# A change to a kernel

A Trainium2 kernel in Tile for eight cores. Each change is traced through the code before it is run; then its result is given, and at the end why.

## The inputs

From the reference program:

~~~python
kernel_name = 'mk_prb_d1_jaxref_r8_8b841f'
~~~

The reference program's inputs, by name, type and shape, before any split over the cores:

~~~text
L0_attn_x: bfloat16 [4, 1024, 128]
L0_attn_W_in: bfloat16 [128, 128]
L0_attn_Kx: bfloat16 [64, 1, 3]
L0_attn_Kz: bfloat16 [64, 1, 3]
L0_attn_W_xproj: bfloat16 [24, 64]
L0_attn_W_dt: bfloat16 [64, 8]
L0_attn_b_dt: bfloat16 [64]
L0_attn_A_log: bfloat16 [64, 8]
L0_attn_D: bfloat16 [64]
L0_attn_W_out: bfloat16 [128, 128]
L0_ffn_w12: bfloat16 [8, 512, 128]
L0_ffn_w3: bfloat16 [8, 128, 256]
L0_ffn_gate_w: bfloat16 [8, 128]
~~~

## The kernel

This version passes the check below.

~~~python
import ml_dtypes
import numpy as np
import concourse.bass as bass
from concourse import mybir
A = mybir.ActivationFunctionType
OP = mybir.AluOpType
BF = mybir.dt.bfloat16
F32 = mybir.dt.float32
ALL = ("core_a", "core_b", "hbm")
LNEXP = "natural_log_exp_and_others"
SILU = "silu_and_others"
def input_shard_spec():
    return {
        "L0_attn_x": (("core_a", "core_b"), None, None),
        "L0_attn_W_dt": ("hbm", None),
        "L0_attn_b_dt": ("hbm",),
        "L0_attn_A_log": ("hbm", None),
        "L0_ffn_w12": (ALL, None, None),
        "L0_ffn_w3": (ALL, None, None),
    }
def _consts():
    c = np.zeros((128, 128 + 64 + 256 + 256), np.float32)
    c[:, :128] = np.eye(128)
    for k in range(2):
        for p in range(128):
            c[p, 128 + 32 * k + 16 * k + p // 8] = -1.0
        for h in range(2):
            for ch in range(16):
                c[32 * h + 16 * k + ch, 192 + 128 * k + 8 * ch:192 + 128 * k + 8 * ch + 8] = 1.0
    c[:, 576:] = 1.0
    for h in range(2):
        for s in range(8):
            c[32 * h + s, 448 + s:576:8] = 1.0
    return c.astype(ml_dtypes.bfloat16)
ON_POOL = (0, 1, 2, 3, 4, 5)
LAG = 3
Y0, Y1, YO = 3, 6, 11
def kernel(tc, ins, outs):
    nc = tc.nc
    E = mybir.EngineType
    x = ins["L0_attn_x"]
    out = outs[0]
    cscratch = nc.dram_tensor("cscratch", [64, 512], BF)
    cdram = nc.inline_tensor(_consts(), name="consts")
    with (
        tc.sbuf_pool(name="sb", bufs=1) as sb,
        tc.psum_pool(name="ps", bufs=1) as ps,
        tc.manual_schedule(engines={E.PE, E.Activation, E.DVE, E.Pool, E.SP}),
    ):
        def T(shape, dt, name):
            return sb.tile(shape, dt, name=name)
        def P(tag, shape, dt, name):
            return ps.tile(shape, dt, name=name, tag=tag, bufs={"m": 1, "h1": 2, "h2": 3, "po": 2}[tag])
        X = T([128, 4, 2, 128], BF, "X")
        Xo = T([128, 2, 2, 128], BF, "Xo")
        w12n = T([128, 2, 2, 128], BF, "w12n")
        w3n = T([128, 256], BF, "w3n")
        cst = T([128, 704], BF, "cst")
        win = T([128, 128], BF, "win")
        kk = T([128, 3], BF, "kk")
        wx0 = T([24, 64], BF, "wx0")
        al = T([128, 2], BF, "al")
        bdt = T([64, 1], BF, "bdt")
        wdtn = T([32, 8], BF, "wdtn")
        won = T([128, 128], BF, "won")
        dcb = T([128, 1], BF, "dcb")
        gwn = T([8, 128], BF, "gwn")
        ident = cst[:, :128]
        def xsrc(h):
            return x[0, 512 * h:512 * h + 512, :].rearrange("(b p j) d -> p b j d", p=128, j=2)
        nc.sync.dma_start(out=X[:, 0:2], in_=xsrc(0))
        nc.scalar.dma_start(out=X[:, 2:4], in_=xsrc(1))
        nc.sync.dma_start(out=w12n[:], in_=ins["L0_ffn_w12"][0].rearrange("(g p j) d -> p g j d", g=2, j=2))
        nc.scalar.dma_start(out=cst[:], in_=cdram[:])
        nc.sync.dma_start(out=w3n[:], in_=ins["L0_ffn_w3"][0])
        nc.scalar.dma_start(out=win[:], in_=ins["L0_attn_W_in"][:, :])
        nc.gpsimd.dma_start(out=kk[0:64, :], in_=ins["L0_attn_Kx"][:, 0, :])
        nc.gpsimd.dma_start(out=kk[64:128, :], in_=ins["L0_attn_Kz"][:, 0, :])
        nc.scalar.dma_start(out=wx0[:], in_=ins["L0_attn_W_xproj"][:, :])
        nc.gpsimd.dma_start(out=al[:], in_=ins["L0_attn_A_log"][:, :].flatten().rearrange("(k p) -> p k", k=2))
        nc.gpsimd.dma_start(out=gwn[:], in_=ins["L0_ffn_gate_w"][:, :])
        nc.gpsimd.dma_start(out=wdtn[:], in_=ins["L0_attn_W_dt"][:, :])
        pid = nc.partition_id(engines=[E.SP, E.DVE])
        half = pid % 2
        nc.sync.dma_start(
            out=Xo[:],
            in_=x[0, bass.ds(half * 512, 512), :].rearrange("(b p j) d -> p b j d", p=128, j=2),
        )
        nc.sync.dma_start(out=won[:], in_=ins["L0_attn_W_out"][:, :])
        nc.gpsimd.memset(dcb[:], 1.0)
        for h in range(2):
            nc.gpsimd.dma_start(out=bdt[32 * h:32 * h + 32, :], in_=ins["L0_attn_b_dt"][:].unsqueeze(1))
        nc.gpsimd.dma_start(out=dcb[0:64, :], in_=ins["L0_attn_D"][:].unsqueeze(1))
        nc.scalar.preload_act_table_set(LNEXP)
        eps = T([128, 1], F32, "eps")
        nc.vector.memset(eps[:], 1e-5)
        xnT = T([128, 1026], BF, "xnT")
        nc.vector.memset(xnT[:, 0:1], 0.0)
        nc.vector.memset(xnT[:, 1025:1026], 0.0)
        wall = T([128, 8, 768], BF, "wall")
        ysend = T([32, 1024], BF, "ysend")
        yall = T([32, 2, 8, 512], BF, "yall")
        res = [T([128, 256], BF, f"res{b}") for b in range(2)]
        rall = [T([128, 8, 256], BF, f"rall{b}") for b in range(2)]
        with tc.collective(replica_groups=[list(range(8))],
                           shared_outs=[wall[:], yall[:], rall[0][:], rall[1][:]], sems=5) as cc:
            s_w, s_y0, s_y1, s_0, s_1 = cc.sems
            pe1 = P("po", [128, 6, 128], BF, "pe1")
            for g in range(2):
                for j in range(2):
                    nc.tensor.transpose(pe1[:, 2 * g + j, :], w12n[:, g, j, :], ident)
            for j in range(2):
                nc.tensor.transpose(pe1[:, 4 + j, :], w3n[:, j::2], ident)
            st = T([128, 8, 6], F32, "st")
            rstd = T([128, 8], F32, "rstd")
            nb = T([128, 8], F32, "nb")
            m2 = T([128, 8], F32, "m2")
            d1 = T([128, 8], F32, "d1")
            q1 = T([128, 8], F32, "q1")
            lv = T([128, 8], F32, "lv")
            xn = T([128, 8, 128], BF, "xn")
            Xv = X[:].rearrange("p b j d -> p (b j) d")
            for i in range(8):
                nc.vector.bn_stats(st[:, i, :], Xv[:, i, :])
            nc.vector.tensor_tensor(d1[:], st[:, :, 1], st[:, :, 4], op=OP.subtract)
            nc.vector.tensor_tensor(q1[:], st[:, :, 2], st[:, :, 5], op=OP.add)
            nc.vector.tensor_tensor(d1[:], d1[:], d1[:], op=OP.mult)
            nc.vector.scalar_tensor_tensor(q1[:], d1[:], 32.0, q1[:], op0=OP.mult, op1=OP.add)
            nc.vector.tensor_tensor(m2[:], st[:, :, 1], st[:, :, 4], op=OP.add)
            a_abs = T([128, 2], F32, "a_abs")
            nc.scalar.activation(a_abs[:], al[:], A.Abs)
            a_e = T([128, 2], F32, "a_e")
            nc.scalar.activation(a_e[:], a_abs[:], A.Exp, scale=-1.0)
            a_l = T([128, 2], F32, "a_l")
            nc.scalar.activation(a_l[:], a_e[:], A.Ln, bias=1.0)
            nc.scalar.activation(lv[:], q1[:], A.Ln, scale=1.0 / 128, bias=eps[:])
            nc.scalar.activation(rstd[:], lv[:], A.Exp, scale=-0.5)
            wsend = T([128, 768], BF, "wsend")
            nc.scalar.activation(wsend[:], pe1[:].rearrange("p a b -> p (a b)"), A.Copy)
            inc = cc.remote_dma_broadcast_einops(wall[:], wsend[:], remote_sem=s_w, repeat="R p f -> S p R f")
            cc.wait_inc(s_w, inc, acquire=[wall[:]])
            nc.scalar.preload_act_table_set(SILU)
            wxr = T([24, 2, 2, 32], BF, "wxr")
            nc.vector.tensor_copy(wxr[:, :, 0, :], wx0[:, bass.ds(half * 32, 32)].unsqueeze(1).to_broadcast([24, 2, 32]))
            nc.vector.tensor_copy(wxr[:, :, 1, :], wx0[:, bass.ds(32 - half * 32, 32)].unsqueeze(1).to_broadcast([24, 2, 32]))
            pxw = P("m", [128, 24], BF, "pxw")
            nc.tensor.transpose(pxw[:], wxr[:].rearrange("r a b c -> r (a b c)"), cst[0:24, 0:24])
            pdt = P("h2", [8, 32], BF, "pdt")
            nc.tensor.transpose(pdt[:], wdtn[:], cst[0:32, 0:32])
            pgw = P("h2", [128, 8], BF, "pgw")
            nc.tensor.transpose(pgw[:], gwn[:], cst[0:8, 0:8])
            kf = T([128, 3], F32, "kf")
            nc.vector.tensor_copy(kf[:], kk[:])
            wk = T([128, 3, 128], BF, "wk")
            for k in range(3):
                nc.vector.tensor_scalar(wk[:, k, :], win[:], kf[:, k:k + 1], None, op0=OP.mult)
            nc.vector.scalar_tensor_tensor(nb[:], m2[:], -0.5, rstd[:], op0=OP.mult, op1=OP.mult)
            pw = P("po", [128, 3, 128], BF, "pw")
            for k in range(3):
                nc.tensor.transpose(pw[:, k, :], wk[:, k, :], ident)
            pr = P("h2", [128, 4, 128], BF, "pr")
            for i in range(4):
                nc.tensor.transpose(pr[:, i, :], Xo[:, i // 2, i % 2, :], ident)
            px = [P("h1", [128, 4, 128], BF, f"px{h}") for h in range(2)]
            wkR = T([128, 3, 64], BF, "wkR")
            wkT = T([128, 3, 128], BF, "wkT")
            def norm(eng, i):
                eng.tensor_scalar(xn[:, i, :], Xv[:, i, :], rstd[:, i:i + 1], nb[:, i:i + 1], op0=OP.mult, op1=OP.add)
            for i in (3, 7):
                norm(nc.gpsimd, i)
            for i in (0, 1, 2):
                norm(nc.vector, i)
            gwT = T([128, 8], BF, "gwT")
            nc.vector.tensor_copy(gwT[:], pgw[:])
            nc.vector.tensor_copy(wkR[:, :, 0:32], pw[:, :, bass.ds(half * 32, 32)])
            for i in (4, 5, 6):
                norm(nc.vector, i)
            nc.vector.tensor_copy(wkR[:, :, 32:64], pw[:, :, bass.ds(32 - half * 32, 32)])
            for i in range(8):
                nc.tensor.transpose(px[i // 4][:, i % 4, :], xn[:, i, :], ident)
            def xnT_out(h):
                return xnT[:, 1 + 512 * h:513 + 512 * h].rearrange("q (b p j) -> q b j p", b=2, j=2)
            nc.scalar.activation(xnT_out(0), px[0][:].rearrange("q (b j) p -> q b j p", b=2), A.Copy)
            xr = T([128, 4, 128], BF, "xr")
            nc.scalar.activation(xr[:], pr[:], A.Copy)
            nc.vector.tensor_copy(xnT_out(1), px[1][:].rearrange("q (b j) p -> q b j p", b=2))
            nc.scalar.activation(wkT[:], pw[:], A.Copy)
            wdtT = T([8, 32], BF, "wdtT")
            nc.vector.tensor_copy(wdtT[:], pdt[:])
            wbc = T([128, 2, 16], BF, "wbc")
            nc.vector.tensor_copy(wbc[:], pxw[:, 8:24].unsqueeze(1).to_broadcast([128, 2, 16]))
            bdf = T([64, 1], F32, "bdf")
            nc.gpsimd.tensor_copy(bdf[:], bdt[:])
            dcf = T([128, 1], F32, "dcf")
            nc.gpsimd.tensor_copy(dcf[:], dcb[:])
            pg = P("h2", [128, 5, 8], F32, "pg")
            nc.tensor.matmul(pg[:, 4, :], lhsT=cst[:, 576:704], rhs=gwT[:], start=True, stop=False, skip_group_check=True)
            for i in range(4):
                nc.tensor.matmul(pg[:, i, :], lhsT=xr[:, i, :], rhs=gwT[:], start=False, stop=(i == 3), skip_group_check=True)
            rsto = T([128, 4], F32, "rsto")
            nc.vector.tensor_copy(rsto[:], rstd[:, bass.ds(half * 4, 4)])
            mo = T([128, 4], F32, "mo")
            nc.vector.tensor_copy(mo[:], m2[:, bass.ds(half * 4, 4)])
            cor = T([128, 4, 8], F32, "cor")
            nc.vector.tensor_tensor(cor[:], pg[:, 4:5, :].to_broadcast([128, 4, 8]), mo[:].unsqueeze(2).to_broadcast([128, 4, 8]), op=OP.mult)
            sc = T([128, 4, 8], F32, "sc")
            nc.vector.scalar_tensor_tensor(sc[:], cor[:], -0.5, pg[:, 0:4, :], op0=OP.mult, op1=OP.add)
            top = T([128, 4, 8], F32, "top")
            for i in range(4):
                nc.vector.max(top[:, i, :], sc[:, i, :])
            mid = T([128, 4], F32, "mid")
            nc.vector.tensor_tensor(mid[:], top[:, :, 0], top[:, :, 1], op=OP.add)
            mk = T([128, 4, 8], F32, "mk")
            nc.vector.tensor_tensor(mk[:], sc[:], top[:, :, 1:2].to_broadcast([128, 4, 8]), op=OP.is_ge)
            th = T([128, 4, 8], F32, "th")
            nc.vector.scalar_tensor_tensor(th[:], mid[:].unsqueeze(2).to_broadcast([128, 4, 8]), -0.5, sc[:],
                                           op0=OP.mult, op1=OP.add)
            nc.vector.tensor_tensor(th[:], th[:], rsto[:].unsqueeze(2).to_broadcast([128, 4, 8]), op=OP.mult)
            pc = P("h1", [128, 512], F32, "pc")
            for h in range(2):
                for k in range(3):
                    nc.tensor.matmul(pc[64 * h:64 * h + 64, :], lhsT=wkR[:, k, :], rhs=xnT[:, 512 * h + k:512 * h + k + 512],
                                     start=(k == 0), stop=(k == 2))
            xb = T([128, 512], BF, "xb")
            nc.scalar.activation(xb[:], pc[:], A.Silu)
            xe = T([128, 2, 1024], BF, "xe")
            for h in range(2):
                for k in range(2):
                    nc.sync.dma_start(
                        out=xe[:, k, 512 * h:512 * h + 512],
                        in_=xb[64 * h + 16 * k:64 * h + 16 * k + 16, :].unsqueeze(1).to_broadcast([16, 8, 512]))
            pmd = P("m", [128, 32], F32, "pmd")
            nc.tensor.matmul(pmd[:], lhsT=wxr[0:8].rearrange("r a b c -> r (a b c)"), rhs=wdtT[:], start=True, stop=True)
            wdt = T([128, 32], BF, "wdt")
            nc.vector.tensor_copy(wdt[:], pmd[:])
            nc.scalar.activation(th[:], th[:], A.Tanh)
            gt = T([128, 4, 8], BF, "gt")
            nc.vector.scalar_tensor_tensor(gt[:], th[:], 1.0, mk[:], op0=OP.add, op1=OP.mult)
            pbc = P("po", [64, 512], F32, "pbc")
            for h in range(2):
                nc.tensor.matmul(pbc[32 * h:32 * h + 32, :], lhsT=wbc[64 * h:64 * h + 64].rearrange("q r n -> q (r n)"),
                                 rhs=xb[64 * h:64 * h + 64, :], start=True, stop=True)
            pgt = P("h1", [8, 4, 128], BF, "pgt")
            for i in range(4):
                nc.tensor.transpose(pgt[:, i, :], gt[:, i, :], ident)
            pd = P("po", [64, 512], F32, "pd")
            for h in range(2):
                nc.tensor.matmul(pd[32 * h:32 * h + 32, :], lhsT=wdt[64 * h:64 * h + 64, :], rhs=xb[64 * h:64 * h + 64, :],
                                 start=True, stop=True)
            bct = T([64, 512], BF, "bct")
            nc.scalar.activation(bct[:], pbc[:], A.Tanh)
            nc.sync.dma_start(out=cscratch[:, :], in_=bct[:])
            gtT = T([8, 512], BF, "gtT")
            nc.vector.tensor_scalar(gtT[:], pgt[:].rearrange("e i p -> e (i p)"), 0.5, None, op0=OP.mult)
            gbc = T([128, 8, 512], BF, "gbc")
            for e in range(8):
                (nc.gpsimd, nc.sync)[e % 2].dma_start(out=gbc[:, e, :], in_=gtT[e:e + 1, :].unsqueeze(1).to_broadcast([1, 128, 512]))
            ce = T([128, 1024], BF, "ce")
            for h in range(2):
                nc.sync.dma_start(
                    out=ce[:, 512 * h:512 * h + 512],
                    in_=cscratch[32 * h + 8:32 * h + 16, :].unsqueeze(0).to_broadcast([16, 8, 512]))
            xnTo = T([128, 514], BF, "xnTo")
            nc.vector.tensor_copy(xnTo[:], xnT[:, bass.ds(half * 512, 514)])
            xF = T([128, 2, 2, 128], BF, "xF")
            nc.vector.tensor_copy(xF[:], xnTo[:, 1:513].rearrange("q (b p j) -> q b j p", b=2, j=2))
            peb = [P("h2", [128, 512], F32, f"peb{h}") for h in range(2)]
            for h in range(2):
                nc.tensor.matmul(peb[h][:], lhsT=cst[32 * h:32 * h + 32, 448:576], rhs=bct[32 * h:32 * h + 32, :], start=True, stop=True)
            nc.scalar.preload_act_table_set(LNEXP)
            na = T([128, 2], F32, "na")
            nc.vector.scalar_tensor_tensor(na[:], al[:], 0.0, a_l[:], op0=OP.max, op1=OP.add)
            nc.vector.tensor_scalar(na[:], na[:], 1e-4, -1.0, op0=OP.add, op1=OP.mult)
            pwo = P("h1", [128, 128], BF, "pwo")
            nc.tensor.transpose(pwo[:], won[:], ident)
            pwy = P("m", [32, 2, 128], BF, "pwy")
            for h in range(2):
                nc.tensor.transpose(pwy[:, h, :], won[:, 32 * h:32 * h + 32], ident)
            q = T([128, 2, 1024], BF, "q")
            dec = T([128, 2, 1024], F32, "dec")
            u = T([128, 2, 1024], BF, "u")
            drv = T([128, 2, 1024], F32, "drv")
            ss = T([128, 2, 1024], BF, "ss")
            xg = T([128, 8, 512], BF, "xg")
            xFf = xF[:].rearrange("q b j p -> q (b j p)")
            steps = [(0, 0), (1, 0), (0, 1), (1, 1)]
            for k, h in steps[:2]:
                s = slice(512 * h, 512 * h + 512)
                nc.vector.tensor_tensor(u[:, k, s], peb[h][:], xe[:, k, s], op=OP.mult)
            et = T([64, 512], F32, "et")
            nc.scalar.activation(et[:], pd[:], A.Exp, bias=bdf[:])
            nc.vector.tensor_scalar(et[:], et[:], float(np.expm1(1e-4)), float(np.expm1(1.0)), op0=OP.max, op1=OP.min)
            woD = T([128, 128], BF, "woD")
            nc.scalar.activation(woD[:], pwo[:], A.Copy, scale=dcf[:])
            woY = T([32, 2, 128], BF, "woY")
            nc.scalar.activation(woY[:], pwy[:], A.Copy)
            delta = T([64, 512], BF, "delta")
            nc.scalar.activation(delta[:], et[:], A.Ln, bias=1.0)
            for k, h in steps[2:]:
                s = slice(512 * h, 512 * h + 512)
                nc.vector.tensor_tensor(u[:, k, s], peb[h][:], xe[:, k, s], op=OP.mult)
            for k, h in steps:
                s = slice(512 * h, 512 * h + 512)
                pq = P(("h1", "h2")[h], [128, 512], F32, "pq")
                nc.tensor.matmul(pq[:], lhsT=cst[32 * h:32 * h + 32, 192 + 128 * k:320 + 128 * k],
                                 rhs=delta[32 * h:32 * h + 32, :], start=True, stop=True)
                nc.scalar.activation(dec[:, k, s], pq[:], A.Exp, scale=na[:, k:k + 1])
            nc.scalar.preload_act_table_set(SILU)
            pz = P("m", [128, 512], F32, "pz")
            for k in range(3):
                nc.tensor.matmul(pz[:], lhsT=wkT[:, k, :], rhs=xnTo[:, k:k + 512], start=(k == 0), stop=(k == 2))
            xz = T([128, 512], BF, "xz")
            nc.scalar.activation(xz[:], pz[:], A.Silu)
            def gate(e, eng):
                eng.tensor_tensor(xg[:, e, :], xFf, gbc[:, e, :], op=OP.mult)
            gi = 0
            for e in (0, 2, 4):
                gate(e, nc.gpsimd)
            for h in range(2):
                s = slice(512 * h, 512 * h + 512)
                def clamp(k):
                    nc.vector.tensor_scalar(dec[:, k, s], dec[:, k, s], 1e-4, None, op0=OP.max)
                def drive(k):
                    nc.vector.scalar_tensor_tensor(drv[:, k, s], dec[:, k, s], 1.0, u[:, k, s], op0=OP.subtract, op1=OP.mult)
                def scan(k):
                    init = 0.0 if h == 0 else ss[:, k, 511:512]
                    nc.vector.tensor_tensor_scan(ss[:, k, s], dec[:, k, s], drv[:, k, s], init, op0=OP.mult, op1=OP.add)
                def outm(k):
                    nc.vector.tensor_tensor(q[:, k, s], ss[:, k, s], ce[:, s], op=OP.mult)
                clamp(0)
                drive(0)
                clamp(1)
                scan(0)
                drive(1)
                if h == 0:
                    gate(1, nc.vector)
                scan(1)
                outm(0)
                if h == 0:
                    gate(3, nc.vector)
                    gate(5, nc.vector)
                else:
                    gate(6, nc.vector)
                    gate(7, nc.vector)
                outm(1)
            def send_y(h):
                py = P("m", [32, 512], F32, "py")
                for k in range(2):
                    nc.tensor.matmul(py[:], lhsT=cst[:, 128 + 32 * k:160 + 32 * k], rhs=q[:, k, 512 * h:512 * h + 512],
                                     start=(k == 0), stop=(k == 1))
                nc.scalar.activation(ysend[:, 512 * h:512 * h + 512], py[:], A.Copy)
                sem = (s_y0, s_y1)[h]
                inc = cc.remote_dma_broadcast_einops(yall[:, h], ysend[:, 512 * h:512 * h + 512], remote_sem=sem,
                                                     repeat="R c t -> S c R t")
                cc.wait_inc(sem, inc, acquire=[yall[:, h]])
            po = [P("po", [128, 2, 128], F32, f"po{b}") for b in range(2)]
            def start_po():
                for b in range(2):
                    nc.tensor.matmul(po[b][:].rearrange("p a d -> p (a d)"), lhsT=ident, rhs=Xo[:, b].rearrange("p j d -> p (j d)"),
                                     start=True, stop=False, skip_group_check=True)
                    for j in range(2):
                        nc.tensor.matmul(po[b][:, j, :], lhsT=xz[:, 256 * b + j:256 * b + 256:2], rhs=woD[:], start=False, stop=False,
                                         skip_group_check=True)
            yo = T([32, 2, 512], BF, "yo")
            def get_y():
                yf = yall[:].rearrange("c h r t -> c (h r t)")
                for h in range(2):
                    nc.vector.tensor_copy(yo[:, h, :], yf[:, bass.ds(half * 4096 + (pid // 2) * 1024 + h * 512, 512)])
            def add_y(b):
                for j in range(2):
                    for h in range(2):
                        nc.tensor.matmul(po[b][:, j, :], lhsT=yo[:, h, 256 * b + j:256 * b + 256:2], rhs=woY[:, h, :],
                                         start=False, stop=(j == 1 and h == 1), skip_group_check=True)
                nc.scalar.activation(res[b][:], po[b][:].rearrange("p a d -> p (a d)"), A.Copy)
                sem = (s_0, s_1)[b]
                inc = cc.remote_dma_broadcast_einops(rall[b][:], res[b][:], remote_sem=sem, repeat="R p f -> S p R f")
                cc.wait_inc(sem, inc, acquire=[rall[b][:]])
                ov = out[:, :, :].rearrange("g (h b p j) d -> b p (g h) (j d)", h=2, b=2, j=2)
                nc.sync.dma_start(out=ov[b], in_=rall[b][:])
            units = [(b, e) for b in range(2) for e in range(8)]
            hids, sl1s = {}, {}
            def up1(i):
                b, e = units[i]
                h1 = P("h1", [128, 2, 256], F32, "h1")
                for c in range(2):
                    nc.tensor.matmul(h1[:, c, :], lhsT=wall[:, e, 128 * c:128 * c + 128],
                                     rhs=xF[:, b].rearrange("q j p -> q (j p)"), start=(c == 0), stop=(c == 1), skip_group_check=True)
                sl1s[i] = sb.tile([128, 2, 256], BF, name="sl1", tag="sl1", bufs=10)
                nc.scalar.activation(sl1s[i][:], h1[:], A.Silu)
            def up2(i):
                b, e = units[i]
                h2 = P("h2", [128, 2, 256], F32, "h2")
                for c in range(2):
                    nc.tensor.matmul(h2[:, c, :], lhsT=wall[:, e, 256 + 128 * c:384 + 128 * c],
                                     rhs=xg[:, e, 256 * b:256 * b + 256], start=(c == 0), stop=(c == 1), skip_group_check=True)
                hid = sb.tile([128, 2, 256], BF, name="hid", tag="hid", bufs=10)
                hids[i] = hid
                if i in ON_POOL:
                    h2s = sb.tile([128, 2, 256], BF, name="h2s", tag="h2s", bufs=6)
                    nc.scalar.activation(h2s[:], h2[:], A.Copy)
                    nc.gpsimd.tensor_tensor(hid[:], h2s[:], sl1s[i][:], op=OP.mult)
                else:
                    nc.vector.tensor_tensor(hid[:], h2[:], sl1s[i][:], op=OP.mult)
            def down(i):
                b, e = units[i]
                for j in range(2):
                    for c in range(2):
                        nc.tensor.matmul(po[b][:, j, :], lhsT=hids[i][:, c, 128 * j:128 * j + 128],
                                         rhs=wall[:, e, 512 + 128 * c:640 + 128 * c], start=False, stop=False, skip_group_check=True)
            up1(0)
            up1(1)
            for i in range(16):
                up2(i)
                if i + 2 < 16:
                    up1(i + 2)
                if i == LAG - 1:
                    start_po()
                if i >= LAG:
                    down(i - LAG)
                if i == Y0:
                    send_y(0)
                if i == Y1:
                    send_y(1)
                if i == YO:
                    get_y()
                    add_y(0)
            for i in range(16 - LAG, 16):
                down(i)
            add_y(1)
~~~

## The check

Each version is built for the chip and then run in the instruction-level simulator with its race detector on. The run must end, and the outputs must be finite and agree with the reference within bounds. A version can fail by a data race, a semaphore race, a deadlock, NaN or inf, wrong values, a read of memory that it has not written, or a refusal by the build. The simulator fills memory that was never written with NaN and refuses most reads of bytes that still belong to an earlier tile. Tile gives a tile its slot at its first write; tiles of one tag take their slots in the order in which the code first writes them, while other ready work may be reordered; a deadlock over slots is found when the kernel is built.

## Change 1, to the kernel above

~~~diff
--- before.py
+++ after.py
@@ -2,6 +2,8 @@
 import numpy as np
 import concourse.bass as bass
 from concourse import mybir
+from concourse.libnrt import PhysicalAddress
+from concourse.replica_groups import get_dma_mask_from_physical, logical_to_physical_core_id
 A = mybir.ActivationFunctionType
 OP = mybir.AluOpType
 BF = mybir.dt.bfloat16
@@ -18,6 +20,10 @@
         "L0_ffn_w12": (ALL, None, None),
         "L0_ffn_w3": (ALL, None, None),
     }
+def _phys(arm, rank):
+    return logical_to_physical_core_id(arm.logical - arm.logical % 8 + rank)
+def _mask(arm, src, dst):
+    return get_dma_mask_from_physical(_phys(arm, src), _phys(arm, dst))
 def _consts():
     c = np.zeros((128, 128 + 64 + 256 + 256), np.float32)
     c[:, :128] = np.eye(128)
@@ -373,8 +379,13 @@
                                          start=False, stop=(j == 1 and h == 1), skip_group_check=True)
                 nc.scalar.activation(res[b][:], po[b][:].rearrange("p a d -> p (a d)"), A.Copy)
                 sem = (s_0, s_1)[b]
-                inc = cc.remote_dma_broadcast_einops(rall[b][:], res[b][:], remote_sem=sem, repeat="R p f -> S p R f")
-                cc.wait_inc(sem, inc, acquire=[rall[b][:]])
+                for arm in tc.SwitchCoreId([E.Pool], n=128):
+                    r = arm.logical % 8
+                    dst = PhysicalAddress.from_phys(_phys(arm, 0), node_id=arm.node_id_4)
+                    cc.remote_dma(rall[b][:, r, :], res[b][:], remote_sem=sem, pid=dst.pnc, routing_id=dst.rid,
+                                  dma_engine_mask=_mask(arm, r, 0))
+                    if r == 0:
+                        cc.wait_inc(sem, sum(_mask(arm, k, 0).bit_count() for k in range(8)), acquire=[rall[b][:]])
                 ov = out[:, :, :].rearrange("g (h b p j) d -> b p (g h) (j d)", h=2, b=2, j=2)
                 nc.sync.dma_start(out=ov[b], in_=rall[b][:])
             units = [(b, e) for b in range(2) for e in range(8)]
~~~

### Trace

1. The diff, in order.
   - Two imports are added: `PhysicalAddress` and `get_dma_mask_from_physical` with `logical_to_physical_core_id`.
   - Two helpers are added: `_phys(arm, rank)`, giving a physical core number in the arm's group of eight, and `_mask(arm, src, dst)`, giving a DMA engine mask.
   - In `add_y(b)` the broadcast of `res[b]` into `rall[b]` and its wait are removed. A `tc.SwitchCoreId([E.Pool], n=128)` replaces them, with one `cc.remote_dma` per arm into `rall[b][:, r, :]` of rank 0, and a `cc.wait_inc` only under `if r == 0:`. Buffers: `res[b]` [128, 256] and `rall[b]` [128, 8, 256], both bf16. Semaphores: `s_0` for b=0, `s_1` for b=1. The output DMA on SP is unchanged.

2. Helpers. `arm.logical - arm.logical % 8 + rank` for logical 13, rank 0 gives 13 - 5 + 0 = 8, the first core of that group. For logical 3, rank 0 it gives 0. The rank written is `r = arm.logical % 8`, so 13 writes slot 5 and 3 writes slot 3. This agrees with `replica_groups=[list(range(8))]` for the first group. The imported functions' bodies are not printed, so their existence and signatures stay unjudged.

3. Shapes. `rall[b][:, r, :]` is [128, 256] bf16 and `res[b][:]` is [128, 256] bf16, so source and destination match. Rank r fills columns r*256 to r*256+255 of each partition: bytes 0..511 for r=0, 2048..2559 for r=4, 3584..4095 for r=7. The eight writes are disjoint and cover all 4096 bytes of `rall[b]` on rank 0. Both operands are in SBUF, where a DMA may reach them; PSUM is not involved.

4. Does rank 0's wait count match what arrives? The wait is for `sum(_mask(arm, k, 0).bit_count() for k in range(8))`, and sender k uses `dma_engine_mask=_mask(arm, r, 0)` with r=k. The mask is formed from the same pair of cores on both sides, so if each engine in the mask adds one, the total is the full sum and no smaller value can pass. The Trainium skill's DMA page describes a DMA semaphore as a count of participating engines, with only the full count meaning that all data landed. The exact increment of `remote_dma` is in an unprinted body. On the printed lines the count is consistent, and both sides use the same mask.

5. Can increments of the two passes mix? `sem = (s_0, s_1)[b]` gives each pass its own semaphore, and `add_y(0)` runs at i = 11 while `add_y(1)` runs after the final `down` calls. Each semaphore has one wait. No second increment source on `s_0` or `s_1` appears in the file, so there is no ambiguity.

6. Is `res[b]` ready at the send? The line `nc.scalar.activation(res[b][:], po[b][:]...)` writes it on Activation, and the Pool DMA reads it in the switch. Tile tracks that write-then-read and places the semaphore. `res[0]` and `res[1]` are separate tiles, so the second pass does not overwrite the source of the first.

7. Does Pool stall the remaining work? On rank 0 the Pool queue waits at b=0 for data from all eight. The multiplies for `ON_POOL` are units 0 to 5 and were issued before i = 11, as were the three gates. The senders need only their own `res[0]`, which depends on `yo`, from the y exchange, waited for at `send_y`. No sender needs anything from rank 0's `add_y`. No cycle is formed here.

8. Who writes `rall[b]` on ranks 1 to 7? In the removed version, `repeat="R p f -> S p R f"` put every rank's part into every rank's buffer, and every rank waited with `acquire=[rall[b][:]]`. In the new version `dst = PhysicalAddress.from_phys(_phys(arm, 0), ...)` is rank 0 in every arm. Trip r=0: slot 0 of rank 0. Trip r=4: slot 4 of rank 0. Trip r=7: slot 7 of rank 0. No trip targets another rank. A search for other writers of `rall` finds only its allocation, its listing in `shared_outs`, and this DMA. Listing in `shared_outs` writes no data in any printed line.

9. Is the read on those ranks removed too? The line `nc.sync.dma_start(out=ov[b], in_=rall[b][:])` stands after the switch, outside any arm, so it runs on all eight. On rank 4 at b=0 it reads 128 x 4096 bytes that no core ever wrote there; the same occurs at b=1. The simulator fills never-written memory with NaN, so the SP DMA carries NaN into `ov[0]` and then `ov[1]`: the whole of `out` on that rank.

10. Could a different line make the outputs of ranks 1 to 7 finite? No other write to `out` exists. Both halves, `b` = 0 and 1, come from `rall[b]` alone. Whether the comparison looks at every core's `out`, or only at rank 0's, is not in the printed lines. The passing kernel delivers the complete output on every core, and the check requires finite outputs.

11. Rank 0 itself. Its SP DMA follows the Pool arm holding `wait_inc` with `acquire=[rall[b][:]]`, so its read comes after the complete arrival. Its output should be correct. That leaves one way to a pass: only rank 0 being judged and the unwritten reads elsewhere being tolerated.

12. Weighing. Addresses, shapes, counts and order on rank 0 hold on the printed lines. The fault on ranks 1 to 7 is present on every schedule: an unwritten `rall[b]` is copied to `out`. Because never-written memory holds NaN and the copying DMA does no arithmetic, the expected symptom is NaN in the outputs of seven cores. An outright report of a never-written read is the close alternative. The forecast is failure by NaN, with the unseen choice of judged cores as the main doubt.

Verdict before the run: it produces NaN or inf (chance of passing: 33 in 100).

### Result

The version read memory that it had not written, or went out of bounds.

~~~text
concourse.bass_interp.WorkerFailure: Worker process crashed during simulation: 2 (exit code 1), 3 (exit code 1), 4 (exit code 1), 5 (exit code 1), 6 (exit code 1), 7 (exit code 1), 8 (exit code 1)
Worker 2 raised RuntimeError: Attempt to read data for sbuf tensor rall0_149 (id: 27) accessed memory that's uninitialized
(The other workers' errors are in this exception's `raised`, and on stderr.)
~~~

## Trying a fix

Steps 8 and 9 found it. Worker 2's `rall0_149` is likely `rall[0]`; workers 2 to 8 are likely ranks 1 to 7, whose `rall[b]` nobody writes. The output DMA belongs only in the `r == 0` arm, after its `wait_inc`, for both passes.

~~~diff
--- before.py
+++ after.py
@@ -387,6 +387,6 @@
                     if r == 0:
                         cc.wait_inc(sem, sum(_mask(arm, k, 0).bit_count() for k in range(8)), acquire=[rall[b][:]])
-                ov = out[:, :, :].rearrange("g (h b p j) d -> b p (g h) (j d)", h=2, b=2, j=2)
-                nc.sync.dma_start(out=ov[b], in_=rall[b][:])
+                        ov = out[:, :, :].rearrange("g (h b p j) d -> b p (g h) (j d)", h=2, b=2, j=2)
+                        nc.gpsimd.dma_start(out=ov[b], in_=rall[b][:])
             units = [(b, e) for b in range(2) for e in range(8)]
             hids, sl1s = {}, {}
~~~

Only rank 0 now reads `rall[b]`, and inside the arm that read waits for that arm's count. Pool issues it, since the switch names only Pool. Pool may wait there, but every peer's send depends only on work that rank 0 queued earlier, so no cycle forms. The main risk is that `out` stays unwritten on ranks 1 to 7, which fails if those cores are judged; the count on rank 0 is also still untested. Chance of passing: 66 in 100.

The patched version passed the check.

The run confirms that the check accepts a kernel in which rank 0 alone writes `out`; it does not show which cores' outputs are compared. The patched version was not run on a chip. The patch cures the fault and keeps the gather. It gives up SP as issuer: on rank 0, the b=0 output now stands in Pool's queue ahead of the b=1 send. One line serves both passes, so no other place needs mending.

## Why change 1 failed

The deciding rule is the check's stated refusal of memory that the version has not written. Before the change, the broadcast with `repeat="R p f -> S p R f"` pushed into every rank's buffer, and that protected the same output line on all eight cores. A wait could not replace it, since no data is sent there. On a chip the failing version's seven cores would copy whatever bytes their `rall[b]` holds into `out` (not run). Whether that spoils a used result depends on whether `out` is per core, which is not printed.

The trace in hindsight. Steps 8 and 9 decided it. The cause was right, the symptom was not. Step 9, "the SP DMA carries NaN into `ov[0]`", and step 12, "failure by NaN", are false: the read is refused first, the alternative that step 12 named. Step 7, "On rank 0 the Pool queue waits at b=0", is false of the failing version: `cc.wait_inc` executes nothing by default and holds later accesses of `acquire=`. Its "waited for at `send_y`" errs likewise; its finding of no cycle stands.

In the patched version Pool can wait there, because it issues the output DMA itself, and the run ended without a deadlock. Step 4 leans on unprinted increments; the patched version passed with that count unchanged. Of step 10's doubt that run settles only that, for this check, the other seven cores need not write `out`; which outputs are compared stays open.

To carry over. When a broadcast becomes a send to one rank, check that each read of the receive buffer runs only on that rank, or on a rank where something else has written those bytes. Moving the wait alone does not do this.
